# A change to a kernel

A Trainium2 kernel in Tile for eight cores. Each change is traced through the code before it is run; then its result is given, and at the end why.

## The inputs

From the reference program:

~~~python
kernel_name = 'mk_vit_tower_d1_tok_img1024_r4_37e685'
~~~

The reference program's inputs, by name, type and shape, before any split over the cores:

~~~text
x: bfloat16 [64, 3, 96, 96]
L0_tok_W: bfloat16 [256, 768]
L0_tok_b: bfloat16 [256]
L0_tok_cls_token: bfloat16 [1, 1, 256]
L0_tok_pos_enc: bfloat16 [1, 37, 256]
L0_attn_time_mix_k: bfloat16 [256]
L0_attn_time_mix_v: bfloat16 [256]
L0_attn_time_mix_r: bfloat16 [256]
L0_attn_time_decay: bfloat16 [256]
L0_attn_time_first: bfloat16 [256]
L0_attn_Wk: bfloat16 [256, 256]
L0_attn_Wv: bfloat16 [256, 256]
L0_attn_Wr: bfloat16 [256, 256]
L0_attn_Wo: bfloat16 [256, 256]
L0_attn_ln_w: bfloat16 [256]
L0_attn_ln_b: bfloat16 [256]
L0_ffn_w_gate: bfloat16 [704, 256]
L0_ffn_w_up: bfloat16 [704, 256]
L0_ffn_w_down: bfloat16 [256, 704]
~~~

## The kernel

This version passes the check below. Lines that stand in the diff are not repeated here, as marked.

~~~python
import ml_dtypes
import numpy as np
from concourse import mybir
from concourse.masks import make_identity
BF = mybir.dt.bfloat16
F16 = mybir.dt.float16
F32R = mybir.dt.float32r
F32 = mybir.dt.float32
I32 = mybir.dt.int32
I16 = mybir.dt.int16
ALU = mybir.AluOpType
ACTF = mybir.ActivationFunctionType
AX = mybir.AxisListType
NB = 8
T = 37
NT = NB * T
TP = T + 1
NP = NB * TP
D = 256
TILES = [(0, 128), (128, 128), (256, 40)]
CHUNKS = [(0, 128), (128, 128), (256, 96), (352, 128), (480, 128), (608, 96)]
EPS = 1e-5
NUDGE = 1.0 - 2.0**-22
def input_shard_spec():
    rows4 = ("core_b", "hbm")
    allc = ("core_a", "core_b", "hbm")
    return {
        "x": (allc, None, None, None),
        "L0_attn_Wk": (rows4, "core_a"),
        "L0_attn_Wv": (rows4, "core_a"),
        "L0_attn_Wr": (rows4, "core_a"),
        "L0_attn_Wo": (rows4, "core_a"),
        "L0_attn_time_mix_k": ("core_a",),
        "L0_attn_time_mix_v": ("core_a",),
        "L0_attn_time_mix_r": ("core_a",),
        "L0_ffn_w_gate": (rows4, "core_a"),
        "L0_ffn_w_up": (rows4, "core_a"),
        "L0_ffn_w_down": (allc, None),
    }
def kernel(tc, ins, outs):
    nc = tc.nc
    out = outs[0]
    groups = [list(range(8))]
    onehot_np = np.zeros((39, NT), np.float32)
    for b in range(NB):
        for t in range(T):
            onehot_np[t, b * T + t] = 1.0
            onehot_np[37 if t else 38, b * T + t] = 1.0
    onehot_d = nc.inline_tensor(onehot_np.astype(ml_dtypes.bfloat16), name="onehotc")
    def step(g, times=1):
        for _ in range(times):
            next(g, None)
    ET = mybir.EngineType
    with (
        tc.sbuf_pool(name="sb", bufs=1) as sb,
        tc.sbuf_pool(name="wk", bufs=3) as wk,
        tc.psum_pool(name="ps", bufs=1) as ps,
    ):
        mm = lambda name, shape=(128, 2, 512), dt=F32: ps.tile(list(shape), dt, name=name, tag="mm2", bufs=3)
        tp = lambda shape, name, dt=BF: ps.tile(shape, dt, name=name, tag="tp", bufs=2)
        bc = lambda ap, n: ap.unsqueeze(2).broadcast_to([ap.shape[0], ap.shape[1], n])
        w_sb = sb.tile([128, 2, 768], BF, name="w_sb")
        x_sb = sb.tile([96, 3, 768], BF, name="x_sb")
        aw = sb.tile([64, 4, 128], BF, name="aw")
        qw = sb.tile([128, 688], BF, name="qw")
        tmix = sb.tile([128, 3], BF, name="tmix")
        pv = sb.tile([128, 8], BF, name="pv")
        posb = sb.tile([39, D], BF, name="posb")
# ... lines 69 to 94 stand in the diff
            nc.gpsimd.dma_start(
                out=tmix[:, i : i + 1], in_=ins["L0_attn_time_mix_" + n][:].rearrange("(p o) -> p o", o=1)
            )
# ... lines 98 to 183 stand in the diff
        qx = sb.tile([128, 43, 16], F32, name="qx")
        qm = sb.tile([128, 43, 16], BF, name="qm")
        qt = sb.tile([128, 43, 16], F32, name="qt")
        wq = sb.tile([128, 512], F32, name="wq")
        wqd = sb.tile([128, 176], BF, name="wqd")
        wd2 = sb.tile([32, 4, 176], BF, name="wd2")
        qwv = qw.rearrange("p (b e) -> p b e", e=16)
        C32 = 2.0**22
        nc.vector.tensor_reduce(qmax[:], qwv, AX.X, ALU.max, apply_absolute_value=True)
        nc.vector.tensor_scalar(qsc[:], qmax[:], 1.0 / 6.0, 1e-12, ALU.mult, ALU.max)
# ... lines 194 to 315 stand in the diff
                remote_sem=cc.sems[1],
                repeat="R p f -> S p R f",
            )
            cc.wait_inc(cc.sems[0], inc, acquire=[frcv[:]])
# ... lines 320 to 355 stand in the diff
                bm[0:n], hc[0:n].rearrange("p k i j -> p k j i"), AX.X, ALU.max, apply_absolute_value=True
            )
            yield
            sc = wk.tile([128, 2, 8], F32, name="sc")
            iv = wk.tile([128, 2, 8], F32, name="iv")
            nc.vector.tensor_scalar(sc[0:n], bm[0:n], r6[0:n, 0:1], 1e-12, ALU.mult, ALU.max)
            yield
            nc.vector.reciprocal(iv[0:n], sc[0:n])
            yield
            nc.vector.tensor_scalar(iv[0:n], iv[0:n], r6[0:n, 1:2], None, ALU.mult)
            yield
            bci = lambda a: a.unsqueeze(2).broadcast_to([n, 2, 16, 8])
            xn = wk.tile([128, 2, 16, 8], F32, name="xn")
            M = wk.tile([128, 2, 16, 8], BF, name="M")
            eng.tensor_tensor(xn[0:n], hc[0:n], bci(iv[0:n]), ALU.mult)
            nc.scalar.activation(M[0:n], xn[0:n], ACTF.Abs, scale=C32)
            yield
            nc.vector.tensor_scalar(M[0:n], M[0:n], 1.5 * C32, None, ALU.max)
            yield
            eng.tensor_tensor(xn[0:n], xn[0:n], M[0:n], ALU.add)
            yield
            eng.tensor_tensor(xn[0:n], xn[0:n], M[0:n], ALU.subtract)
            yield
            xq = wk.tile([128, 2, 16, 8], F32, name="xq")
            eng.tensor_tensor(xq[0:n], xn[0:n], bci(sc[0:n]), ALU.mult)
            xqp = tp([128, 2, 128], "xqp", F32)
            for k in range(2):
                nc.tensor.transpose(xqp[:, k, 0:n], xq[0:n, k].rearrange("p i j -> p (i j)"), ident32[0:n, 0:n])
            if i < 2:
                xqT = sb.tile([128, 2, 128], F32R, name="xqT_%d" % i)
                nc.scalar.copy(xqT[:, :, 0:n], xqp[:, :, 0:n])
                xqTs[i] = xqT
# ... lines 388 to 393 stand in the diff
                n = TILES[i][1]
                for w, dst in ((0, gps), (176, ups)):
                    for s in range(2):
                        for k in range(2):
                            nc.tensor.matmul(
                                dst[0:n, s, 0:352],
                                xqTs[i][:, k, 0:n],
                                frcv_v[:, 2 * s : 2 * s + 2, k, w : w + 176],
                                start=(k == 0),
                                stop=(k == 1),
                            )
                return gps[0:n, :, 0:352], ups[0:n, :, 0:352]
            gu = mm("gu2")
            for a, w in ((0, 0), (1, 176)):
                for s in range(2):
                    for k in range(2):
                        nc.tensor.matmul(
                            gu[0:104, a, 0:352],
                            xqz[:, k, 64 - 64 * s : 168 - 64 * s],
                            frcv_v[:, 2 * s : 2 * s + 2, k, w : w + 176],
                            start=(s == 0 and k == 0),
                            stop=(s == 1 and k == 1),
                        )
            return gu[0:104, 0:1, 0:352], gu[0:104, 1:2, 0:352]
        ocs = [sb.tile([128, 256], BF, name="oc%d" % i) for i in range(3)]
        orcvs = [sb.tile([128, 8, 256], BF, name="orcv%d" % i) for i in range(3)]
        def ffn(i):
            t0, n = TILES[i]
            H = 2 if i < 2 else 1
            p = n if i < 2 else 104
            B = 2 * H
            gv, uv = gate_up(i)
            sg = sb.tile([128, H, 352], F32, name="sg%d" % i)
            nc.scalar.activation(sg[0:p], gv, ACTF.Silu)
            yield
            hh = sb.tile([128, B, 16, 11], F32, name="hh%d" % i)
            nc.vector.tensor_tensor(hh[0:p].rearrange("p (a c) i j -> p a (c i j)", a=H), sg[0:p], uv, ALU.mult)
            yield
            bm = sb.tile([128, B, 11], F32, name="hbm%d" % i)
            nc.vector.tensor_reduce(
                bm[0:p], hh[0:p].rearrange("p a i j -> p a j i"), AX.X, ALU.max, apply_absolute_value=True
            )
            yield
            sc = sb.tile([128, B, 11], F32, name="hsc%d" % i)
            iv = sb.tile([128, B, 11], F32, name="hiv%d" % i)
            scb = sb.tile([128, B, 11], BF, name="hscb%d" % i)
            nc.vector.tensor_scalar(sc[0:p], bm[0:p], 1.0 / 6.0, 1e-12, ALU.mult, ALU.max)
            yield
            nc.vector.reciprocal(iv[0:p], sc[0:p])
            nc.gpsimd.tensor_copy(scb[0:p], sc[0:p])
            yield
            bci = lambda a: a.unsqueeze(2).broadcast_to([p, B, 16, 11])
            xn = sb.tile([128, B, 16, 11], F16, name="hxn%d" % i)
            M = sb.tile([128, B, 16, 11], BF, name="hM%d" % i)
            if i < 2:
                bx = lambda a, b: iv[0:p, a:b].unsqueeze(2).broadcast_to([p, b - a, 16, 11])
                nc.gpsimd.tensor_tensor(xn[0:p, 3:4], hh[0:p, 3:4], bx(3, 4), ALU.mult)
                nc.vector.tensor_tensor(xn[0:p, 0:3], hh[0:p, 0:3], bx(0, 3), ALU.mult)
            else:
                nc.gpsimd.tensor_tensor(xn[0:p], hh[0:p], bci(iv[0:p]), ALU.mult)
            nc.scalar.activation(M[0:p], xn[0:p], ACTF.Abs, scale=512.0)
            yield
            nc.vector.tensor_scalar(M[0:p], M[0:p], 768.0, None, ALU.max)
            yield
            nc.vector.tensor_tensor(xn[0:p], xn[0:p], M[0:p], ALU.add)
            yield
            nc.vector.tensor_tensor(xn[0:p], xn[0:p], M[0:p], ALU.subtract)
            yield
            hq = hqs[i]
            hqv = hq[0:p, 0 : B * 176].rearrange("p (a i j) -> p a i j", a=B, i=16)
            nc.vector.tensor_tensor(hqv, xn[0:p], bci(scb[0:p]), ALU.mult)
            C = 3 * H
            hqp = tp([128, C, 128], "hqp%d" % i)
            for ch in range(C):
                o = CHUNKS[ch][0]
                nc.tensor.transpose(hqp[:, ch, 0:p], hq[0:p, o : o + 128], ident[0:p, 0:p])
# ... lines 470 to 498 stand in the diff
            replica_groups=groups, shared_outs=[orcvs[i][0 : TILES[i][1]] for i in range(3)], sems=3
        ) as cc:
            incs = []
            for i, (t0, n) in enumerate(TILES):
                incs.append(
                    cc.remote_dma_broadcast_einops(
                        orcvs[i][0:n], ocs[i][0:n], remote_sem=cc.sems[i], repeat="R p f -> S p R f"
                    )
                )
            for i, (t0, n) in enumerate(TILES):
                cc.wait_inc(cc.sems[i], incs[i], acquire=[orcvs[i][0:n]])
        man.__exit__(None, None, None)
        of = out.rearrange("b t d -> (b t) d").rearrange("(r n) d -> n r d", r=8)
        for i, (t0, n) in enumerate(TILES):
            (nc.sync, nc.scalar, nc.sync)[i].dma_start(out=of[t0 : t0 + n], in_=orcvs[i][0:n])
~~~

## The check

Each version is built for the chip and then run in the instruction-level simulator with its race detector on. The run must end, and the outputs must be finite and agree with the reference within bounds. A version can fail by a data race, a semaphore race, a deadlock, NaN or inf, wrong values, a read of memory that it has not written, or a refusal by the build. The simulator fills memory that was never written with NaN and refuses most reads of bytes that still belong to an earlier tile. Tile gives a tile its slot at its first write; tiles of one tag take their slots in the order in which the code first writes them, while other ready work may be reordered; a deadlock over slots is found when the kernel is built. The race detector takes semaphore waits and drains, with what follows from them, as order. Queue order serves between TensorE's matmuls and transposes, except in the row-tile case below; on another engine it does not order a compute instruction's write after an earlier compute instruction's read, whatever the distance. It also counts as data races, when nothing orders them, two engines on one PSUM bank and 32-partition quadrant, reads included; two matmuls from different row tiles of one tiling mode into one bank and quadrant; and two Pool instructions in which different Q7 cores both read or both write the same 16 partitions, the cores being counted from each operand's start partition. A wait on an engine's compute instruction covers its earlier compute instructions. Most reads of SBUF or PSUM bytes last written under another tensor's name are refused, padding included.

## Change 1, to the kernel above

~~~diff
--- before.py
+++ after.py
@@ -69,26 +69,28 @@
         onehot = sb.tile([39, NT], BF, name="onehot")
         ident = sb.tile([128, 128], BF, name="ident")
         ident32 = sb.tile([128, 128], F32, name="ident32")
+        wmop = sb.tile([128, 512], BF, name="wmop")
+        man = tc.manual_schedule(engines={ET.PE, ET.Activation, ET.DVE, ET.Pool, ET.SP})
+        man.__enter__()
         nc.vector.memset(qw[64:128, 0:512], 0.0)
+        nc.vector.memset(wmop[:], 0.0)
         xv = ins["x"].rearrange("b c (g q) w -> c g b (q w)", q=8)
-        nc.scalar.dma_start(
-            out=w_sb[:], in_=ins["L0_tok_W"][:, :].rearrange("(h p) f -> p h f", p=128)
-        )
+        wv = ins["L0_tok_W"][:, :].rearrange("(h p) f -> h p f", p=128)
+        for i, n in enumerate(("gate", "up")):
+            nc.scalar.dma_start(
+                out=qw[0:88, 256 * i : 256 * i + 256].rearrange("p (g c) -> p g c", g=2),
+                in_=ins["L0_ffn_w_" + n][:, :].rearrange("(g p) c -> p g c", g=2),
+            )
+        nc.scalar.dma_start(out=w_sb[:, 0, :], in_=wv[0])
         for c in range(3):
             nc.sync.dma_start(out=x_sb[:, c, :], in_=xv[c])
+        nc.sync.dma_start(out=w_sb[:, 1, :], in_=wv[1])
         for i, n in enumerate(("Wk", "Wr", "Wv", "Wo")):
             nc.sync.dma_start(out=aw[:, i, :], in_=ins["L0_attn_" + n][:, :])
         nc.sync.dma_start(out=onehot[:], in_=onehot_d[:, :])
-        for i, n in enumerate(("gate", "up")):
-            nc.sync.dma_start(
-                out=qw[0:88, 256 * i : 256 * i + 256].rearrange("p (g c) -> p g c", g=2),
-                in_=ins["L0_ffn_w_" + n][:, :].rearrange("(g p) c -> p g c", g=2),
-            )
-        nc.sync.dma_start(
+        nc.gpsimd.dma_start(
             out=qw[:, 512:688], in_=ins["L0_ffn_w_down"][:, :].rearrange("r (P f) -> P r f", P=4)
         )
-        man = tc.manual_schedule(engines={ET.PE, ET.Activation, ET.DVE, ET.Pool})
-        man.__enter__()
         make_identity(nc, ident32[:])
         nc.gpsimd.tensor_copy(ident[:], ident32[:])
         for i, n in enumerate("krv"):
@@ -98,86 +100,23 @@
         nc.gpsimd.dma_start(out=posb[0:37, :], in_=ins["L0_tok_pos_enc"][0])
         nc.gpsimd.dma_start(out=posb[37:38, :], in_=ins["L0_tok_b"][:].rearrange("(o d) -> o d", o=1))
         nc.gpsimd.dma_start(out=posb[38:39, :], in_=ins["L0_tok_cls_token"][0])
-        for i, n in enumerate(("ln_w", "ln_b", "time_decay", "time_first")):
-            nc.gpsimd.dma_start(
-                out=pv[:, 2 * i : 2 * i + 2], in_=ins["L0_attn_" + n][:].rearrange("(k p) -> p k", p=128)
-            )
         xT = sb.tile([128, 6, NT], BF, name="xT")
         xTv = xT.rearrange("p f (b t) -> p f b t", t=T)
         xtT = sb.tile([128, 2, NP + 2], F32R, name="xtT")
         zero = sb.tile([128, NP], F32, name="zero")
         mhalf = sb.tile([128, 2], F32, name="mhalf")
-        r6c = sb.tile([128, 2], F32, name="r6c")
         xqz = sb.tile([128, 2, 168], F32R, name="xqz")
         dsnd = sb.tile([128, 6, 32], BF, name="dsnd")
         nc.vector.memset(xTv[:, :, :, 0:1], 0.0)
         xtv = xtT[:, :, 0:NP].rearrange("p k (b t) -> p k b t", t=TP)
         nc.vector.memset(xtv[:, :, :, 0:1].bitcast(F32), 0.0)
         nc.vector.memset(xtT[:, :, NP : NP + 2].bitcast(F32), 0.0)
-        nc.gpsimd.memset(zero[:], 0.0)
-        nc.gpsimd.memset(mhalf[:], -0.5)
-        nc.gpsimd.memset(r6c[:, 0:1], 1.0 / 6.0)
-        nc.gpsimd.memset(r6c[:, 1:2], -NUDGE)
-        wT = sb.tile([128, 6, 256], BF, name="wT")
-        asnd = sb.tile([128, 448], F32R, name="asnd")
-        arcv = sb.tile([128, 7, 8, 64], F32R, name="arcv")
-        mixs = sb.tile([128, 2, 3], F32, name="mixs")
-        xcs = []
-        for c in range(3):
-            xc = wk.tile([96, 6, 128], BF, name="xc")
-            nc.vector.tensor_copy(
-                xc.rearrange("p n (q e) -> p n q e", e=16),
-                x_sb[:, c, :].rearrange("p (q n e) -> p n q e", q=8, e=16),
-            )
-            xcs.append(xc)
-        def xpart(c):
-            xtp = tp([128, 6, 96], "xtp")
-            for nw in range(6):
-                nc.tensor.transpose(xtp[:, nw, :], xcs[c][:, nw, :], ident[0:96, 0:96])
-            src = xtp.rearrange("p w (n h b) -> p h b n w", h=2, b=8)
-            for h in range(2):
-                dst = xTv[:, 2 * c + h, :, 1:].rearrange("p b (n w) -> p b n w", w=6)
-                (nc.vector.tensor_copy if h == 0 else nc.scalar.copy)(dst, src[:, h])
-        def wpart(hf):
-            wtp = mm("wtp", (128, 2, 1024), BF)
-            for f in range(6):
-                nc.tensor.transpose(
-                    wtp[:, 0, f * 128 : f * 128 + 128], w_sb[:, hf, f * 128 : f * 128 + 128], ident[:]
-                )
-            (nc.scalar.copy if hf == 0 else nc.vector.tensor_copy)(
-                wT[:, :, hf * 128 : hf * 128 + 128], wtp[:, 0, 0:768].rearrange("p (f d) -> p f d", f=6)
-            )
-        xpart(0)
-        wpart(0)
-        wpart(1)
-        xpart(1)
-        xpart(2)
-        apt = tp([128, 4, 64], "apt")
-        for i in range(4):
-            nc.tensor.transpose(apt[:, i, :], aw[:, i, :], ident[0:64, 0:64])
-        nc.vector.tensor_copy(mixs[:, 0, :], tmix[:])
-        nc.vector.tensor_scalar(mixs[:, 1, :], tmix[:], -1.0, 1.0, ALU.mult, ALU.add)
-        for i in range(3):
-            for j in range(2):
-                nc.vector.tensor_scalar(
-                    asnd[:, (2 * i + j) * 64 : (2 * i + j + 1) * 64],
-                    apt[:, i, :],
-                    mixs[:, j, i : i + 1],
-                    None,
-                    ALU.mult,
-                )
-        nc.vector.tensor_scalar(asnd[:, 384:448], apt[:, 3, :], 0.5, None, ALU.mult)
-        with tc.collective(replica_groups=groups, shared_outs=[arcv[:]], sems=1) as cc:
-            inc = cc.remote_dma_broadcast_einops(
-                arcv[:],
-                asnd.rearrange("p (j f) -> p j f", j=7),
-                remote_sem=cc.sems[0],
-                repeat="R p j f -> S p j R f",
-            )
-            cc.wait_inc(cc.sems[0], inc, acquire=[arcv[:]])
-        arcv_v = arcv.rearrange("p j (k P) f -> p j k (P f)", k=2)
-        nc.gpsimd.memset(xqz[:].bitcast(F32), 0.0)
-        nc.gpsimd.memset(dsnd[96:128], 0.0)
+        nc.vector.memset(mhalf[:], -0.5)
+        nc.vector.memset(zero[:], 0.0)
+        def warm(k):
+            wt = mm("warm")
+            for _ in range(k):
+                nc.tensor.matmul(wt[:, 0, :], wmop[:, 0:128], wmop[:], start=True, stop=True)
         qmax = sb.tile([128, 43], F32, name="qmax")
         qsc = sb.tile([128, 43], F32, name="qsc")
         qinv = sb.tile([128, 43], F32, name="qinv")
@@ -194,122 +133,226 @@
         nc.vector.reciprocal(qinv[:], qsc[:])
         nc.vector.tensor_scalar(qinv[:], qinv[:], NUDGE, None, ALU.mult)
         nc.gpsimd.tensor_tensor(qx[:], qwv, bc(qinv[:], 16), ALU.mult)
+        for i, n in enumerate(("ln_w", "ln_b", "time_decay", "time_first")):
+            nc.gpsimd.dma_start(
+                out=pv[:, 2 * i : 2 * i + 2], in_=ins["L0_attn_" + n][:].rearrange("(k p) -> p k", p=128)
+            )
+        wT = sb.tile([128, 6, 256], BF, name="wT")
+        asnd = sb.tile([128, 7, 64], F32R, name="asnd")
+        arcvs = [sb.tile([128, j, 8, 64], F32R, name="arcv%d" % i) for i, j in enumerate((2, 2, 3))]
+        mixs = sb.tile([128, 2, 3], F32, name="mixs")
+        xcs = []
+        def xcopy(c):
+            xc = wk.tile([96, 6, 128], BF, name="xc")
+            nc.vector.tensor_copy(
+                xc.rearrange("p n (q e) -> p n q e", e=16),
+                x_sb[:, c, :].rearrange("p (q n e) -> p n q e", q=8, e=16),
+            )
+            xcs.append(xc)
+        def xpart(c):
+            xtp = tp([128, 6, 96], "xtp")
+            for nw in range(6):
+                nc.tensor.transpose(xtp[:, nw, :], xcs[c][:, nw, :], ident[0:96, 0:96])
+            src = xtp.rearrange("p w (n h b) -> p h b n w", h=2, b=8)
+            for h in range(2):
+                dst = xTv[:, 2 * c + h, :, 1:].rearrange("p b (n w) -> p b n w", w=6)
+                (nc.vector.tensor_copy if h == 0 else nc.scalar.copy)(dst, src[:, h])
+        def wpart(hf):
+            wtp = mm("wtp", (128, 2, 1024), BF)
+            for f in range(6):
+                nc.tensor.transpose(
+                    wtp[:, 0, f * 128 : f * 128 + 128], w_sb[:, hf, f * 128 : f * 128 + 128], ident[:]
+                )
+            nc.scalar.copy(
+                wT[:, :, hf * 128 : hf * 128 + 128], wtp[:, 0, 0:768].rearrange("p (f d) -> p f d", f=6)
+            )
+        warm(8)
+        xcopy(0)
+        xpart(0)
+        wpart(0)
+        xcopy(1)
+        xcopy(2)
+        xpart(1)
+        xpart(2)
+        wpart(1)
+        nc.scalar.activation(qm[:], qx[:], ACTF.Abs, scale=C32)
+        apt = tp([128, 4, 64], "apt")
+        for i in range(4):
+            nc.tensor.transpose(apt[:, i, :], aw[:, i, :], ident[0:64, 0:64])
+        nc.vector.tensor_copy(mixs[:, 0, :], tmix[:])
+        nc.vector.tensor_scalar(mixs[:, 1, :], tmix[:], -1.0, 1.0, ALU.mult, ALU.add)
+        for i in range(3):
+            for j in range(2):
+                if i < 2:
+                    nc.vector.tensor_scalar(asnd[:, 2 * i + j], apt[:, i, :], mixs[:, j, i : i + 1], None, ALU.mult)
+                else:
+                    nc.scalar.activation(asnd[:, 2 * i + j], apt[:, i, :], ACTF.Copy, scale=mixs[:, j, i : i + 1])
+        nc.scalar.activation(asnd[:, 6], apt[:, 3, :], ACTF.Copy, scale=0.5)
+        nc.vector.tensor_scalar(qm[:], qm[:], 1.5 * C32, None, ALU.max)
+        with tc.collective(replica_groups=groups, shared_outs=[a[:] for a in arcvs], sems=3) as cc:
+            incs = []
+            for g, (lo, hi) in enumerate(((0, 2), (2, 4), (4, 7))):
+                incs.append(
+                    cc.remote_dma_broadcast_einops(
+                        arcvs[g][:], asnd[:, lo:hi], remote_sem=cc.sems[g], repeat="R p j f -> S p j R f"
+                    )
+                )
+            for g in range(3):
+                cc.wait_inc(cc.sems[g], incs[g], acquire=[arcvs[g][:]])
+        arv = [a[:, j].rearrange("p (k P) f -> p k (P f)", k=2) for a in arcvs for j in range(a.shape[1])]
+        G_, D_ = (0, 32), (32, 43)
+        def round_fp4(lo, hi):
+            nc.gpsimd.tensor_tensor(qt[:, lo:hi], qx[:, lo:hi], qm[:, lo:hi], ALU.add)
+            nc.gpsimd.tensor_tensor(qx[:, lo:hi], qt[:, lo:hi], qm[:, lo:hi], ALU.subtract)
+        round_fp4(*G_)
         pvf = sb.tile([128, 6], F32, name="pvf")
+        first = sb.tile([128, 2], F32, name="first")
+        silu1 = sb.tile([128, 1], F32, name="silu1")
+        dec = sb.tile([128, 2], F32, name="dec")
+        dec2 = sb.tile([128, 2], F32, name="dec2")
+        decf = sb.tile([128, 2, NP], F32, name="decf")
         nc.scalar.copy(pvf[:], pv[:, 0:6])
-        first = sb.tile([128, 2], F32, name="first")
         nc.scalar.activation(first[:], pv[:, 6:8], ACTF.Exp)
-        silu1 = sb.tile([128, 1], F32, name="silu1")
         nc.scalar.activation(silu1[:], zero[:, 0:1], ACTF.Silu)
-        dec = sb.tile([128, 2], F32, name="dec")
         nc.scalar.activation(dec[:], pvf[:, 4:6], ACTF.Tanh, scale=0.5)
-        dec2 = sb.tile([128, 2], F32, name="dec2")
         nc.scalar.activation(dec2[:], dec[:], ACTF.Copy, scale=0.5, bias=0.5)
-        nc.scalar.activation(qm[:], qx[:], ACTF.Abs, scale=C32)
-        decf = sb.tile([128, 2, NP], F32, name="decf")
         for k in range(2):
             nc.scalar.activation(decf[:, k, :], zero[:], ACTF.Identity, bias=dec2[:, k : k + 1])
-        nc.gpsimd.memset(decf.rearrange("p k (b t) -> p k b t", t=TP)[:, :, :, 0:1], 0.0)
         hs, ha = [], []
         hpa, hpb = mm("hpa"), mm("hpb")
         for i, (t0, n) in enumerate(TILES):
             hs.append((hpa, hpa, hpb)[i][0:n, i % 2, 0:256])
-            nc.tensor.matmul(hs[i], onehot[:, t0 : t0 + n], posb[:], start=True, stop=False)
-        for fs in ((0,), (1,), (2,), (3, 4, 5)):
+        for fs in ((0,), (1,), (2,), (3, 4, 5, 6)):
             for i, (t0, n) in enumerate(TILES):
                 for f in fs:
-                    nc.tensor.matmul(hs[i], xT[:, f, t0 : t0 + n], wT[:, f, :], start=False, stop=(f == 5))
-        mvs, rrs, xhs = [], [], []
-        for i, (t0, n) in enumerate(TILES):
-            st = wk.tile([128, 6], F32, name="st")
-            mv = wk.tile([128, 2], F32, name="mv")
-            nc.vector.bn_stats(st[0:n], hs[i])
-            nc.vector.bn_aggr(mv[0:n], st[0:n])
-            ve = wk.tile([128, 2], F32, name="ve")
+                    if f < 6:
+                        nc.tensor.matmul(hs[i], xT[:, f, t0 : t0 + n], wT[:, f, :], start=(f == 0), stop=False)
+                    else:
+                        nc.tensor.matmul(hs[i], onehot[:, t0 : t0 + n], posb[:], start=False, stop=True)
+        warm(6)
+        sts = [wk.tile([128, 6], F32, name="st") for _ in range(3)]
+        mvs = [wk.tile([128, 2], F32, name="mv") for _ in range(3)]
+        ves = [wk.tile([128, 2], F32, name="ve") for _ in range(3)]
+        rrs = [wk.tile([128, 2], F32, name="rr") for _ in range(3)]
+        def stat(i):
+            nc.vector.bn_stats(sts[i][0 : TILES[i][1]], hs[i])
+        def aggr(i):
+            n = TILES[i][1]
+            mv, ve, rr = mvs[i], ves[i], rrs[i]
+            nc.vector.bn_aggr(mv[0:n], sts[i][0:n])
             nc.vector.tensor_scalar(ve[0:n, 1:2], mv[0:n, 1:2], 1.0 + EPS, EPS * EPS, ALU.mult, ALU.add)
-            nc.vector.tensor_scalar(ve[0:n, 0:1], mv[0:n, 1:2], EPS, None, ALU.add)
-            rr = wk.tile([128, 2], F32, name="rr")
-            nc.gpsimd.tensor_tensor(rr[0:n], ve[0:n], mhalf[0:n], ALU.pow)
-            mvs.append(mv)
-            rrs.append(rr)
+            nc.gpsimd.tensor_tensor(rr[0:n, 1:2], ve[0:n, 1:2], mhalf[0:n, 1:2], ALU.pow)
+        stat(0)
+        stat(1)
+        aggr(0)
+        stat(2)
+        aggr(1)
+        aggr(2)
         xps = [tp([128, NT], "xps", F32) for _ in range(2)]
         for i, (t0, n) in enumerate(TILES):
             xh = wk.tile([128, 256], F32, name="xh")
             nc.vector.tensor_scalar(xh[0:n], hs[i], mvs[i][0:n, 0:1], rrs[i][0:n, 1:2], ALU.subtract, ALU.mult)
             for k in range(2):
                 nc.tensor.transpose(xps[k][:, t0 : t0 + n], xh[0:n, k * 128 : k * 128 + 128], ident32[0:n, 0:n])
+            if i < 2:
+                warm(1)
         xpv = [a.rearrange("p (b t) -> p b t", t=T) for a in xps]
         nc.scalar.activation(xtv[:, 1, :, 1:], xpv[1], ACTF.Identity, bias=pvf[:, 3:4], scale=pvf[:, 1:2])
         nc.vector.tensor_scalar(xtv[:, 0, :, 1:], xpv[0], pvf[:, 0:1], pvf[:, 2:3], ALU.mult, ALU.add)
+        nc.gpsimd.memset(decf.rearrange("p k (b t) -> p k b t", t=TP)[:, :, :, 0:1], 0.0)
         for i, (t0, n) in enumerate(TILES):
             s1 = wk.tile([128, 2], F32, name="s1")
+            nc.gpsimd.tensor_scalar(ves[i][0:n, 0:1], mvs[i][0:n, 1:2], EPS, None, ALU.add)
+            nc.gpsimd.tensor_tensor(rrs[i][0:n, 0:1], ves[i][0:n, 0:1], mhalf[0:n, 0:1], ALU.pow)
             nc.gpsimd.tensor_scalar(s1[0:n, 0:1], rrs[i][0:n, 0:1], 1.0, None, ALU.add)
             nc.gpsimd.tensor_scalar(s1[0:n, 1:2], mvs[i][0:n, 0:1], rrs[i][0:n, 0:1], -1.0, ALU.mult, ALU.mult)
             hat = wk.tile([128, 256], F32, name="hat")
             nc.scalar.activation(hat[0:n], hs[i], ACTF.Identity, bias=s1[0:n, 1:2], scale=s1[0:n, 0:1])
             ha.append(hat)
-        nc.vector.tensor_scalar(qm[:], qm[:], 1.5 * C32, None, ALU.max)
-        for lo, hi in ((32, 43), (0, 32)):
-            nc.gpsimd.tensor_tensor(qt[:, lo:hi], qx[:, lo:hi], qm[:, lo:hi], ALU.add)
-            nc.gpsimd.tensor_tensor(qx[:, lo:hi], qt[:, lo:hi], qm[:, lo:hi], ALU.subtract)
-            if lo == 0:
-                break
-            nc.gpsimd.tensor_tensor(
-                wqd.rearrange("p (i j) -> p j i", i=16), qx[:, 32:43, :], bc(qsc[:, 32:43], 16), ALU.mult
-            )
-            for P in range(4):
-                nc.sync.dma_start(out=wd2[:, P, :], in_=wqd[32 * P : 32 * P + 32, :])
         nc.gpsimd.tensor_tensor(
             wq.rearrange("p (g i j) -> p g j i", g=4, i=16),
             qx[:, 0:32, :].rearrange("p (g j) i -> p g j i", g=4),
             qsc[:, 0:32].rearrange("p (g j) -> p g j", g=4).unsqueeze(3).broadcast_to([128, 4, 8, 16]),
             ALU.mult,
         )
-        kps, vps, rps = mm("kps"), mm("vps"), mm("rps")
+        fsnd = sb.tile([128, 352], F32R, name="fsnd")
+        frcv = sb.tile([128, 8, 352], F32R, name="frcv")
+        drcv = sb.tile([128, 8, 6, 32], BF, name="drcv")
+        def gather_gate_up():
+            fpt = tp([128, 4, 88], "fpt", F32)
+            for g in range(4):
+                nc.tensor.transpose(fpt[:, g, :], wq[0:88, g * 128 : g * 128 + 128], ident32[0:88, 0:88])
+            for g in range(2):
+                nc.scalar.copy(
+                    fsnd[:, g * 176 : g * 176 + 176].rearrange("p (i j) -> p j i", i=16),
+                    fpt[:, 2 * g : 2 * g + 2, :].rearrange("p a b -> p (a b)").rearrange("p (j i) -> p j i", i=16),
+                )
+        krs, vps = [mm("kr0"), None], None
         zT = sb.tile([128, 2, NT], F32R, name="zT")
         v37 = lambda a: a.rearrange("p (b t) -> p b t", t=TP)[:, :, 0:T]
         for m in range(2):
-            for i, dst in ((0, kps), (1, rps), (2, vps)):
+            if m == 1:
+                krs[1] = mm("kr1")
+            kr = krs[m]
+            for i in range(3):
+                if i == 2 and m == 0:
+                    vps = mm("vps")
+                dst = kr[:, i, 0:NP] if i < 2 else vps[:, m, 0:NP]
                 for j in range(2):
                     for k in range(2):
                         nc.tensor.matmul(
-                            dst[:, m, 0:NP],
-                            arcv_v[:, 2 * i + j, k, 128 * m : 128 * m + 128],
+                            dst,
+                            arv[2 * i + j][:, k, 128 * m : 128 * m + 128],
                             xtT[:, k, 1 - j : 1 - j + NP],
                             start=(j == 0 and k == 0),
                             stop=(j == 1 and k == 1),
                         )
             S = wk.tile([128, NP], F32, name="S")
-            nc.vector.tensor_tensor_scan(S[:], decf[:, m, :], kps[:, m, 0:NP], 0.0, ALU.mult, ALU.add)
+            nc.vector.tensor_tensor_scan(S[:], decf[:, m, :], kr[:, 0, 0:NP], 0.0, ALU.mult, ALU.add)
             G = wk.tile([128, NP], F32, name="G")
-            nc.vector.scalar_tensor_tensor(G[:], S[:], first[:, m : m + 1], kps[:, m, 0:NP], ALU.mult, ALU.add)
+            nc.vector.scalar_tensor_tensor(G[:], S[:], first[:, m : m + 1], kr[:, 0, 0:NP], ALU.mult, ALU.add)
             th = wk.tile([128, NP], F32, name="th")
-            nc.scalar.activation(th[:], rps[:, m, 0:NP], ACTF.Tanh, scale=0.5)
+            nc.scalar.activation(th[:], kr[:, 1, 0:NP], ACTF.Tanh, scale=0.5)
             VR = wk.tile([128, NP], F32, name="VR")
             nc.vector.scalar_tensor_tensor(VR[:], th[:], 1.0, vps[:, m, 0:NP], ALU.add, ALU.mult)
             (nc.gpsimd if m == 0 else nc.vector).tensor_tensor(
                 zT[:, m, :].rearrange("p (b t) -> p b t", t=T), v37(G), v37(VR), ALU.mult
             )
-        fsnd = sb.tile([128, 352], F32R, name="fsnd")
-        frcv = sb.tile([128, 8, 352], F32R, name="frcv")
-        drcv = sb.tile([128, 8, 6, 32], BF, name="drcv")
-        fpt = tp([128, 4, 88], "fpt", F32)
-        for g in range(4):
-            nc.tensor.transpose(fpt[:, g, :], wq[0:88, g * 128 : g * 128 + 128], ident32[0:88, 0:88])
-        for g in range(2):
-            nc.scalar.copy(
-                fsnd[:, g * 176 : g * 176 + 176].rearrange("p (i j) -> p j i", i=16),
-                fpt[:, 2 * g : 2 * g + 2, :].rearrange("p a b -> p (a b)").rearrange("p (j i) -> p j i", i=16),
-            )
-        dpt = tp([128, 6, 32], "dpt")
-        wd2f = wd2.rearrange("p a b -> p (a b)")
-        for ch in range(6):
-            o, n = CHUNKS[ch]
-            nc.tensor.transpose(dpt[0:n, ch, :], wd2f[:, o : o + n], ident[0:32, 0:32])
-        nc.scalar.copy(dsnd[0:96], dpt[0:96])
-        for s in range(2):
-            nc.scalar.copy(dsnd[96:128, 3 * s : 3 * s + 2], dpt[96:128, 3 * s : 3 * s + 2])
+        gather_gate_up()
         with tc.collective(replica_groups=groups, shared_outs=[frcv[:], drcv[:]], sems=2) as cc:
             inc = cc.remote_dma_broadcast_einops(frcv[:], fsnd[:], remote_sem=cc.sems[0], repeat="R p f -> S p R f")
+            round_fp4(*D_)
+            nc.gpsimd.tensor_tensor(
+                wqd.rearrange("p (i j) -> p j i", i=16), qx[:, 32:43, :], bc(qsc[:, 32:43], 16), ALU.mult
+            )
+            for P in range(4):
+                nc.sync.dma_start(out=wd2[:, P, :], in_=wqd[32 * P : 32 * P + 32, :])
+            wd2f = wd2.rearrange("p a b -> p (a b)")
+            nc.gpsimd.memset(dsnd[96:128], 0.0)
+            def down_shard():
+                dpt = tp([128, 6, 32], "dpt")
+                for ch in range(6):
+                    o, n = CHUNKS[ch]
+                    nc.tensor.transpose(dpt[0:n, ch, :], wd2f[:, o : o + n], ident[0:32, 0:32])
+                nc.scalar.copy(dsnd[0:96], dpt[0:96])
+                for s in range(2):
+                    nc.scalar.copy(dsnd[96:128, 3 * s : 3 * s + 2], dpt[96:128, 3 * s : 3 * s + 2])
+            hqs = [sb.tile([128, 736 if i < 2 else 384], BF, name="hq%d" % i) for i in range(3)]
+            nc.gpsimd.memset(xqz[:].bitcast(F32), 0.0)
+            for i in range(3):
+                nc.gpsimd.memset(hqs[i][:, 704 if i < 2 else 352 :], 0.0)
+            ypss = []
+            for i, (t0, n) in enumerate(TILES):
+                if i != 1:
+                    yps = mm("yps")
+                y = yps[0:n, i % 2, 0:256]
+                nc.tensor.matmul(y, ident32[0:n, 0:n], ha[i][0:n], start=True, stop=False)
+                for k in range(2):
+                    nc.tensor.matmul(y, zT[:, k, t0 : t0 + n], arv[6][:, k, :], start=False, stop=(k == 1))
+                ypss.append(y)
+            warm(8)
+            down_shard()
+            warm(6)
             inc2 = cc.remote_dma_broadcast_einops(
                 drcv.rearrange("p r a b -> p r (a b)"),
                 dsnd.rearrange("p a b -> p (a b)"),
@@ -320,36 +363,28 @@
             cc.wait_inc(cc.sems[1], inc2, acquire=[drcv[:]])
         frcv_v = frcv.rearrange("p (k P) f -> p P k f", k=2)
         h2s, xqTs = [None] * 3, [None] * 3
+        r6c = sb.tile([128, 2], F32, name="r6c")
+        nc.gpsimd.memset(r6c[:, 0:1], 1.0 / 6.0)
+        nc.gpsimd.memset(r6c[:, 1:2], -NUDGE)
         def ln2(i):
             t0, n = TILES[i]
             eng = nc.gpsimd if i == 2 else nc.vector
-            yps = mm("yps")
-            y = yps[0:n, 0, 0:256]
-            for k in range(2):
-                nc.tensor.matmul(y, zT[:, k, t0 : t0 + n], arcv_v[:, 6, k, :], start=(k == 0), stop=(k == 1))
-            h2 = sb.tile([128, 256], F32, name="h2_%d" % i)
-            h2s[i] = h2
-            nc.vector.tensor_tensor(h2[0:n], y, ha[i][0:n], ALU.add)
-            yield
+            y = ypss[i]
             st = wk.tile([128, 6], F32, name="st2")
             mv = wk.tile([128, 2], F32, name="mv2")
-            nc.vector.bn_stats(st[0:n], h2[0:n])
+            nc.vector.bn_stats(st[0:n], y)
             yield
             nc.vector.bn_aggr(mv[0:n], st[0:n])
+            hc = wk.tile([128, 2, 16, 8], F32, name="hc")
+            nc.scalar.activation(
+                hc[0:n], y.rearrange("p (k j i) -> p k i j", k=2, i=16), ACTF.Identity, bias=mv[0:n, 0:1], scale=-1.0
+            )
             ve = wk.tile([128, 1], F32, name="ve2")
             rr = wk.tile([128, 1], F32, name="rr2")
             nc.vector.tensor_scalar(ve[0:n], mv[0:n, 1:2], EPS, None, ALU.add)
             nc.gpsimd.tensor_tensor(rr[0:n], ve[0:n], mhalf[0:n, 0:1], ALU.pow)
             r6 = wk.tile([128, 2], F32, name="r6")
             nc.gpsimd.tensor_tensor(r6[0:n], rr[0:n].broadcast_to([n, 2]), r6c[0:n], ALU.mult)
-            hc = wk.tile([128, 2, 16, 8], F32, name="hc")
-            nc.scalar.activation(
-                hc[0:n],
-                h2[0:n].rearrange("p (k j i) -> p k i j", k=2, i=16),
-                ACTF.Identity,
-                bias=mv[0:n, 0:1],
-                scale=-1.0,
-            )
             yield
             bm = wk.tile([128, 2, 8], F32, name="bm")
             nc.vector.tensor_reduce(
@@ -388,6 +423,10 @@
             else:
                 nc.scalar.copy(xqz[:, :, 64 : 64 + n], xqp[:, :, 0:n])
             yield
+        def keep_h2(i):
+            n = TILES[i][1]
+            h2s[i] = sb.tile([128, 256], F32, name="h2_%d" % i)
+            nc.scalar.copy(h2s[i][0:n], ypss[i])
         def gate_up(i):
             if i < 2:
                 gps, ups = mm("gps"), mm("ups")
@@ -470,29 +509,30 @@
             hqT = sb.tile([128, C, 128], BF, name="hqT%d" % i)
             (nc.scalar.copy if i < 2 else nc.vector.tensor_copy)(hqT[:, :, 0:p], hqp[:, :, 0:p])
             d = tp([128, 256], "dps%d" % i, F32)
+            nc.tensor.matmul(d[0:n], ident32[0:n, 0:n], h2s[i][0:n], start=True, stop=False)
             for ch in range(6):
                 K = CHUNKS[ch][1]
                 lhs = hqT[0:K, ch, 0:n] if i < 2 else hqT[0:K, ch % 3, 64 * (ch // 3) : 64 * (ch // 3) + n]
-                nc.tensor.matmul(d[0:n], lhs, drcv[0:K, :, ch, :], start=(ch == 0), stop=(ch == 5))
-            yield
-            nc.vector.tensor_tensor(ocs[i][0:n], h2s[i][0:n], d[0:n], ALU.add)
-            yield
-        hqs = [sb.tile([128, 736 if i < 2 else 384], BF, name="hq%d" % i) for i in range(3)]
-        for i in range(3):
-            nc.gpsimd.memset(hqs[i][:, 704 if i < 2 else 352 :], 0.0)
+                nc.tensor.matmul(d[0:n], lhs, drcv[0:K, :, ch, :], start=False, stop=(ch == 5))
+            yield
+            (nc.scalar.copy if i < 2 else nc.vector.tensor_copy)(ocs[i][0:n], d[0:n])
+            yield
         L = [ln2(i) for i in range(3)]
         F = [ffn(i) for i in range(3)]
         A0, A1, A2 = L
+        KEEP = [15, 17, 19]
         B0, B1, B2 = F
         order = [
-            A0, A0, A1, A0, A1, A2, A1, A2, A2,
+            A0, A1, A0, A2, A1, A2,
             A0, A0, A1, A0, A1, A0, A1, A0, A1, A2, A1, A0, A0, A2, A0, A2, A0, A2,
             A2, B0, A1, A1, A2, A1, A1, B1, A2, A2, A2,
-            B0, B0, B0, B1, B0, B0, B1, B0, B0, B1, B0, B1, B0, B1, B2, B2, B2, B1, B1, B2, B1, B2, B1,
+            B0, B0, B0, B1, B0, B0, B2, B1, B0, B0, B1, B0, B1, B0, B1, B2, B2, B1, B1, B2, B1, B2, B1,
             B2, B0, B2, B2, B2, B2, B1, B2,
         ]
-        for g in order:
+        for k, g in enumerate(order):
             step(g)
+            if k in KEEP:
+                keep_h2(KEEP.index(k))
         for g in L + F:
             assert next(g, None) is None
         with tc.collective(
~~~

### Trace

1. Hunks in order.
 - Setup: `wmop` (1 KiB) added; `manual_schedule` entered earlier and now with `ET.SP`; loads of `w_sb`, `qw` spread over the scalar, sync and gpsimd queues.
 - Middle of setup: `zero`, `mhalf` memsets move to DVE; `warm(k)` added on tag `mm2`; x/W transposes move after the `qmax` block; `arcv` becomes three tiles with `sems=3`; part of `asnd` goes to ACT.
 - Statistics and attention: `round_fp4` split; one-hot matmul becomes last of each `hs` group; stats reordered; `kps/rps/vps` become `kr0`, `vps`, `kr1`.
 - Second collective: down-projection work, `yps`, `warm` moved inside it.
 - `ln2`/`ffn`: residuals added by identity matmuls, `keep_h2`, new `order`, `KEEP`.

2. Loads. `nc.vector.memset(qw[64:128, 0:512], 0.0)` precedes the DMAs into `qw[0:88, ...]` in code order, so Tile orders the overlapping rows 64–87. Gate and up fill rows 0–87 of columns 0–511, the memset rows 88–127, the down DMA all 128 rows of 512–687. `wv[0]` and `wv[1]` are `[128, 768]` and fill both halves of `w_sb`. All bytes of `qw` and `w_sb` are written. SP's own order (x, W, aw, onehot, wd2) contains no load waiting on a later one.

3. Queue cycles at the start. DVE's `qmax` needs `qw`; its `qinv` feeds Pool's `qx`, which feeds ACT's `qm` Abs, which feeds DVE's max. On DVE `qinv` stands before `xcopy(0)`; on ACT the Abs stands after the `wT` copies; DVE's max stands after the `asnd` products. Does Pool wait on DVE before it issues something DVE needs? The down DMA, the identities, `tmix` and `posb` come before `qx` on Pool. No cycle.

4. `wmop` and `warm`. `nc.vector.memset(wmop[:], 0.0)` writes all of it before PE reads. Each `warm` matmul writes 512 fp32, one bank, with `start=True`; the result has no reader, so the tile is released by PE's own work.

5. `mm2`, three slots of two banks, first half. First writes: warm(8), wtp0, wtp1, hpa, hpb, warm(6), warm, warm, kr0, vps, kr1. hpa and hpb stay live until the `hat` activations; the warms and then kr0 use the third slot. vps needs hpa, freed by hats 0 and 1; kr1 needs hpb, freed by hat 2. Could a hat wait for kr0 or vps? Hats read `s1` from Pool, and Pool issues `s1` before `zT`. ACT issues the hats before `th`. No cycle.

6. `hs` groups. `start=(f == 0)` opens each; f = 6 selects the one-hot branch with `stop=True`. Banks: hpa bank 0, hpa bank 1, hpb bank 0. The interleaved groups are in separate banks, so one start clears no other group's bits; this is the per-bank zero region of the Trainium skill's PSUM page.

7. `arcvs`. Sizes 2, 2, 3 flatten in `arv` to indices 0–6, and `asnd[:, 2*i+j]` uses 0–5 with 6 for Wo: the old indices. Each broadcast has its own semaphore, waited once with its own tile acquired. `asnd` through ACT: `ACTF.Copy` with a `[128,1]` scale. Is that legal? The Trainium skill's ScalarE page allows scale as a per-partition pointer; bias stays the default. Output F32R from ACT also occurs in `nc.scalar.copy(xqT...)`.

8. Statistics. Three tiles each of st, mv, ve, rr on three slots. `aggr` writes columns 1 of `ve`, `rr`; columns 0 are written on Pool before `s1` reads `rr[:,0:1]`. `mhalf` is written by DVE before both pow uses. Nothing unwritten is read.

9. FP4 of the weights. `round_fp4(*G_)` precedes `wq`; `round_fp4(*D_)` precedes `wqd`; the four sync DMAs fill `wd2` before the `dpt` transposes. Chunks 2 and 5 leave `dpt[96:128]` unwritten; the copies there take only `3*s : 3*s+2`, chunks 0, 1, 3, 4. `dsnd[96:128]` is memset before these ACT copies, so the send reads only written bytes.

10. Work inside the second collective. `fsnd` is complete before the first broadcast and `dsnd` before the second; each has its own semaphore, and both waits stand at the end. Nothing inside reads `frcv` or `drcv`; `yps` reads `arv[6]`, acquired earlier. PE order is yps, warm(8), dpt, warm(6); `zT` and `wd2` need no later PE work. The handshake's code is not printed, and no printed line depends circularly on it.

11. `yps`. Tiles 0 and 1 share one mm tile in banks 0 and 1; `if i != 1` makes a new one for tile 2. Identity times `ha` opens with `start=True`, then two F32R matmuls add. For n = 40 the K is 40 and then 128: is that a row-tile race? These are different tiling modes, both starting at row 0, rather than different row tiles of one mode; the counted race does not apply. fp32 identity keeps `ha` while only one nonzero term enters each sum.

12. `mm2`, second half. The yps pair holds two slots; the two warms share the third. gps0 and ups0 need two. Indices in `order`: first line 0–5, second 6–23, third 24–34. `keep_h2` runs after 15, 17, 19; B0 first runs at 25. By then `bn_stats`, `hc` (at 2, 4, 5) and the keeps have been issued, so both yps are released. B1 at 31: gps1 takes a free slot, ups1 the one freed by Silu 0 at 25. B2 at 41: ups0 was read at 35 and ups1 at 38. Slots suffice.

13. Step counts, since the final assert sees None either way. `ln2` has 11 yields; A0 is 2+9, A1 2+5+4, A2 2+4+5: 11 each. The last A0 is at 22, before B0 at 25; A1 at 30, before B1 at 31; A2 at 34, before B2 at 41. `ffn` has 11 yields; B0 and B1 reach step 11 at 59 and 64, B2 at 65. Every copy to `ocs` is emitted.

14. `tp`, two slots. At 48 hqp0 and dps0 take both. At 57 hqp1 reuses hqp0's slot; dps1 can use hqp1's after the ACT copy, or else dps0's after `ocs0` at 59. In the latter case ACT must reach `ocs0`: between lie `hqT1` and B2's Abs at 58, whose input comes from Pool; neither needs dps1. At 63 hqp2 and dps2 likewise follow `ocs0` and `hqT2`, or `ocs1` at 64, whose inputs are ready. No cycle under either allocation.

15. `d` groups. Identity times `h2s[i]` starts, chunk matmuls continue with `start=False` and stop at 5. `h2s[i][0:n]` was written by `keep_h2`. The bank has only this group. `hqs` tails 704–735 and 352–383 are memset on Pool before the transposes read them, and `xqz` is zeroed before the copy into columns 64–103.

16. PSUM sharing between engines. DVE reads kr bank 0, ACT bank 1; DVE and ACT both read yps and hs banks, and these are pairs that Tile orders by bank. No unordered pair appears.

17. Weighing. No fault was found. The riskiest new access is gps0/ups0 taking the `yps` slots; `KEEP = [15, 17, 19]` ahead of B0 at 25 closes it. Residual doubt lies in the pointer scale on `Copy` and in the unseen collective code around interleaved work. The forecast is a pass.

Verdict before the run: it passes the check (chance of passing: 80 in 100).

### Result

The version passed the check.

## Why change 1 passed

A near version deadlocked:

~~~text
concourse.bass_interp.DeadlockException: Deadlock detected!
Tile warm_458 (needed by I-459, InstMatmult from kernel.py::119) is waiting for a slot of tag 'mm2' of pool 'ps' (bufs=3); all of that tag's slots are held by yps_446, yps_450, yps_454.
If the tiles on a line above must be live at the same time, raise bufs= for their tag or give some of them another tag.
Core 0, ins I-460, InstMatmult from kernel.py::119 deadlocked waiting for instruction I-459, InstMatmult from kernel.py::119 to start in instruction I-460
Core 0, ins I-461, InstMatmult from kernel.py::119 deadlocked waiting for instruction I-460, InstMatmult from kernel.py::119 to start in instruction I-461
[cut]
~~~

From that version to this one (the hunks that bear on the fault; 4 others are left out):

~~~diff
--- before.py
+++ after.py
@@ -338,6 +344,7 @@
             ypss = []
             for i, (t0, n) in enumerate(TILES):
-                yps = mm("yps")
-                y = yps[0:n, 0, 0:256]
+                if i != 1:
+                    yps = mm("yps")
+                y = yps[0:n, i % 2, 0:256]
                 nc.tensor.matmul(y, ident32[0:n, 0:n], ha[i][0:n], start=True, stop=False)
                 for k in range(2):
~~~

The easiest place to break is tag `mm2`, three slots, at `warm(8)` after the `yps` matmuls. `if i != 1: yps = mm("yps")` puts tiles 0 and 1 into the two banks of one tile, through `yps[0:n, i % 2, 0:256]`. Two slots are then held and the third is free for `warm`.

The near version had `yps = mm("yps")` for each tile. Its message names exactly that state: `warm_458` waits for a slot of `mm2`, all held by `yps_446, yps_450, yps_454`.

Those slots could not empty. The `yps` tiles are released after their readers, among them the `hc` activations and `nc.scalar.copy(h2s[i][0:n], ypss[i])`, all on ACT. With the schedule manual, ACT stands first at `nc.scalar.copy(dsnd[0:96], dpt[0:96])`, whose `dpt` transposes stand on PE behind `warm(8)`. PE waits for ACT and ACT for PE. The message shows the PE half (I-460 behind I-459); the ACT half is read from the code.

The deciding rule is in the message: live tiles of one tag may not exceed `bufs=3`. By the check's own text a deadlock over slots is found at the build, so the near version never got as far as its run.

On a chip. No chip run of this version is shown, and a pass in the simulator leaves that open.

The trace in hindsight. The forecast was right. Step 12 decided it: "The yps pair holds two slots; the two warms share the third", which is the state the near version lacked. It did not trace what would happen with three held: the cycle through ACT's `dsnd` copies.

Step 17 placed the greatest risk at the `gps0`/`ups0` slots, closed by `KEEP`; the near version stopped earlier in the code, at `warm`. The recounted indices (B0 at 25, B1 at 31, B2 at 41, 11 yields each) hold.

Step 10 left the collective's unprinted code open. That doubt and the one about a pointer scale on `ACTF.Copy` are settled for the simulator by the pass.

To carry over. When filler matmuls under a manual schedule take a slot of a shared PSUM tag, count the tiles live there, and check that the readers freeing them do not stand, on their engine, behind work that needs later instructions of the filler's engine.
